# A change to a kernel

A Trainium2 kernel in Tile. Each change is traced through the code before it is run; then its result is given, and at the end why.

## The inputs

From the reference program:

~~~python
kernel_name = 'mk_macaron_d1_jaxref_r8_4bf8b1'
~~~

The reference program's inputs, by name, type and shape:

~~~text
L0_attn_x: float32 [4, 512, 256]
L0_attn_Wq: float32 [256, 256]
L0_attn_bq: float32 [256]
L0_attn_Wk: float32 [256, 256]
L0_attn_bk: float32 [256]
L0_attn_Wv: float32 [256, 256]
L0_attn_bv: float32 [256]
L0_attn_Wo: float32 [256, 256]
L0_attn_bo: float32 [256]
L0_ffn_Wg: float32 [8, 256, 256]
L0_ffn_Wu: float32 [8, 256, 256]
L0_ffn_Wd: float32 [8, 256, 256]
L0_ffn_Wr: float32 [256, 8]
L0_ffn_temperature: float32 [1]
~~~

## The kernel

This version passes the check below.

~~~python
import math
from contextlib import ExitStack
from types import SimpleNamespace
import concourse.bass as bass
import concourse.tile as tile
from concourse import mybir
from concourse.bass import IndirectOffsetOnAxis
from concourse._compat import with_exitstack
F32 = mybir.dt.float32
F16 = mybir.dt.float16
BF16 = mybir.dt.bfloat16
I32 = mybir.dt.int32
AF = mybir.ActivationFunctionType
ALU = mybir.AluOpType
AX = mybir.AxisListType
PSUM = bass.MemoryType.PSUM
DRAM = bass.MemoryType.DRAM
P = 128
B, T, D = 4, 512, 256
NT = T // P
E = 8
H, HD = 16, 16
CAP = 256
XS = 64.0
WS = 64.0
HS = 64.0
QS = 16.0
VS = 16.0
MS = QS * QS
MSHIFT = 28.0
RW = 1024.0
CENTER = 1.0 / math.e
LOWER = 0.5 - math.log(4.0 / 3.0)
UPPER = 0.5
PRI = 100
LEAD = 6
EPS = 1e-5
TINY = 1e-8
class Kern:
    def __init__(self, ctx, tc, ins, out):
        self.tc, self.nc, self.ins, self.out = tc, tc.nc, ins, out
        pool = lambda name, bufs, **kw: ctx.enter_context(tc.tile_pool(name=name, bufs=bufs, **kw))
        self.const = pool("const", 1)
        self.dram = pool("dram", 1, space=DRAM)
        self.s1 = pool("s1", 1)
        self.s2 = pool("s2", 2)
        self.s3 = pool("s3", 3)
        self.s4 = pool("s4", 8)
        self.sX = pool("sX", 3)
        self.sP = pool("sP", 8)
        self.p_gu = pool("p_gu", 3, space=PSUM)
        self.p_s = pool("p_s", 3, space=PSUM)
        self.p_av = pool("p_av", 1, space=PSUM)
        self.p_m = pool("p_m", 1, space=PSUM)
    def mark(self, label):
        pass
    def constants(self):
        nc, c = self.nc, self.const
        ones = c.tile([P, P], F16, name="ones")
        nc.gpsimd.memset(ones, 1.0)
        self.ones = ones
        ident = c.tile([P, P], F16, name="ident")
        nc.gpsimd.affine_select(ident, ones, pattern=[[1, P]], compare_op=ALU.is_equal, fill=0.0, base=0, channel_multiplier=-1)
        self.ident = ident
        ones32 = c.tile([P, P], F32, name="ones32")
        nc.gpsimd.memset(ones32, 1.0)
        ident32 = c.tile([P, P], F32, name="ident32")
        nc.gpsimd.affine_select(ident32, ones32, pattern=[[1, P]], compare_op=ALU.is_equal, fill=0.0, base=0, channel_multiplier=-1)
        self.ident32 = ident32
        tri = c.tile([P, P], F16, name="tri")
        nc.gpsimd.affine_select(tri, ones, pattern=[[1, P]], compare_op=ALU.is_gt, fill=0.0, base=0, channel_multiplier=-1)
        self.tri = tri
        causal = c.tile([P, T], BF16, name="causal")
        nc.gpsimd.memset(causal, 0.0)
        nc.gpsimd.affine_select(causal[:, T - P:T], causal[:, T - P:T], pattern=[[-1, P]], compare_op=ALU.is_ge, fill=-1e30, base=0, channel_multiplier=1)
        self.causal = causal
        maskt = c.tile([P, P], BF16, name="maskt")
        nc.gpsimd.memset(maskt, 0.0)
        nc.gpsimd.affine_select(maskt, maskt, pattern=[[1, P]], compare_op=ALU.is_ge, fill=-1e30, base=0, channel_multiplier=-1)
        self.maskt = maskt
        identb = c.tile([P, P], BF16, name="identb")
        nc.vector.tensor_copy(identb, ident)
        self.identb = identb
        iota = c.tile([P, P, E], F16, name="iota")
        nc.gpsimd.iota(iota, pattern=[[1, P], [0, E]], base=0, channel_multiplier=0, allow_small_or_imprecise_dtypes=True)
        self.iota = iota
        tok = c.tile([P, NT], F32, name="tok")
        nc.gpsimd.iota(tok, pattern=[[P, NT]], base=0, channel_multiplier=1, allow_small_or_imprecise_dtypes=True)
        self.tok = tok
        code = c.tile([P, E], F32, name="code")
        nc.gpsimd.iota(code, pattern=[[-1, E]], base=E, channel_multiplier=0, allow_small_or_imprecise_dtypes=True)
        self.code = code
        zero = c.tile([P, D], F32, name="zero")
        nc.gpsimd.memset(zero, 0.0)
        self.zero = zero
        zrow = c.tile([P, T], F16, name="zrow")
        nc.gpsimd.memset(zrow, 0.0)
        cmax = c.tile([P, E], F32, name="cmax")
        nc.gpsimd.memset(cmax, 0.0)
        self.cmax = cmax
        self.qst, self.kst = [], []
        krow = c.tile([2, 4, T], F16, name="krow")
        nc.gpsimd.memset(krow, MS)
        self.qlo = []
        for i in range(3):
            lo = self.dram.tile([8, 2 * HD, T], F16, name=f"qlo{i}")
            nc.sync.dma_start(lo[:, HD:2 * HD], zrow)
            self.qlo.append(lo)
            q = c.tile([P, 4, T], F16, name=f"qst{i}")
            k = c.tile([P, 4, T], F16, name=f"kst{i}")
            nc.gpsimd.memset(q, 0.0)
            nc.gpsimd.memset(k, 0.0)
            for j in range(2):
                nc.sync.dma_start(k[64 * j + 48:64 * j + 50], krow)
            self.qst.append(q)
            self.kst.append(k)
        self.vx = []
        for i in range(2):
            v = c.tile([P, NT * H * 17 + 15], F32, name=f"vx{i}")
            nc.gpsimd.memset(v, 1.0)
            self.vx.append(v)
    def split(self, w32, wt, scale):
        nc = self.nc
        nc.scalar.activation(wt[:, :, 0], w32, AF.Copy, scale=scale)
        nc.vector.scalar_tensor_tensor(wt[:, :, 1], w32, scale, wt[:, :, 0], op0=ALU.mult, op1=ALU.subtract)
    def load_split(self, src, name, n=D):
        w32 = self.s2.tile([P, 2, n], F32, name="f32_" + str(n))
        self.nc.sync.dma_start(w32, src.rearrange("(c p) f -> p c f", p=P))
        wt = self.const.tile([P, 2, 2, n], F16, name=name)
        self.split(w32, wt, WS)
        return wt
    def small_weights(self):
        nc, c = self.nc, self.const
        self.wr = self.load_split(self.ins["Wr"], "wr", E)
        tmp = c.tile([P, 1], F32, name="tmpr")
        nc.sync.dma_start(tmp, self.ins["temperature"].partition_broadcast(P))
        invt = c.tile([P, 1], F32, name="invt")
        nc.vector.reciprocal(invt, tmp)
        ht = c.tile([P, 1], F32, name="ht")
        nc.vector.tensor_scalar(ht, invt, 0.5 / (XS * WS), None, ALU.mult)
        self.ht = ht
    def attn_weights(self):
        nc, c = self.nc, self.const
        self.wq = self.load_split(self.ins["WqT"], "wq")
        self.wk = self.load_split(self.ins["WkT"], "wk")
        self.wv = self.load_split(self.ins["WvT"], "wv")
        self.wo = self.load_split(self.ins["WoT"], "wo")
        for n in ("bq", "bk"):
            b_ = c.tile([P, 2], F32, name=n + "0")
            nc.sync.dma_start(b_, self.ins[n].rearrange("(c p) -> p c", p=P))
            bs = c.tile([P, 2], F32, name=n + "s")
            nc.vector.tensor_scalar(bs, b_, QS, None, ALU.mult)
            setattr(self, n, bs)
        bv = c.tile([P, D], F32, name="bv")
        nc.sync.dma_start(bv, self.ins["bv"].partition_broadcast(P))
        nc.vector.tensor_scalar(bv, bv, VS, None, ALU.mult)
        self.bv = bv
        bo = c.tile([P, D], F32, name="bo")
        nc.sync.dma_start(bo, self.ins["bo"].partition_broadcast(P))
        self.bo = bo
    def ffn_weights(self, e):
        if e == 0:
            self.wg, self.wu, self.wd = [], [], []
        self.wg.append(self.load_split(self.ins["Wg"][e], f"wg{e}"))
        self.wu.append(self.load_split(self.ins["Wu"][e], f"wu{e}"))
        self.wd.append(self.load_split(self.ins["Wd"][e], f"wd{e}"))
    def layer_norm(self, x, pk):
        nc, s = self.nc, self.s2
        st = s.tile([P, NT, 6], F32, name="st")
        mv = s.tile([P, NT, 2], F32, name="mv")
        for t in range(NT):
            nc.vector.bn_stats(st[:, t, :], x[:, t, :])
        for t in range(NT):
            nc.vector.bn_aggr(mv[:, t, :], st[:, t, :])
        v = s.tile([P, NT], F32, name="ve")
        nc.vector.tensor_scalar(v, mv[:, :, 1], EPS, None, ALU.add)
        i0 = s.tile([P, NT], I32, name="i0")
        nc.vector.tensor_scalar(i0, v.bitcast(I32), 1, None, ALU.arith_shift_right)
        y = s.tile([P, NT], F32, name="y0")
        nc.vector.tensor_scalar(y.bitcast(I32), i0, -1.0, float(0x5F3759DF), ALU.mult, ALU.add)
        for i in range(3):
            a = s.tile([P, NT], F32, name="nwa")
            nc.vector.tensor_tensor(a, y, y, ALU.mult)
            b = s.tile([P, NT], F32, name="nwb")
            nc.vector.scalar_tensor_tensor(b, a, -0.5, v, op0=ALU.mult, op1=ALU.mult)
            y2 = s.tile([P, NT], F32, name="nwy")
            nc.vector.scalar_tensor_tensor(y2, b, 1.5, y, op0=ALU.add, op1=ALU.mult)
            y = y2
        rs = s.tile([P, NT], F32, name="rs")
        nc.vector.tensor_scalar(rs, y, XS, None, ALU.mult)
        nb = s.tile([P, NT], F32, name="nb")
        nc.vector.scalar_tensor_tensor(nb, mv[:, :, 0], -1.0, rs, op0=ALU.mult, op1=ALU.mult)
        xs = x
        for t in range(NT):
            nc.scalar.activation(xs[:, t, :], x[:, t, :], AF.Identity, scale=rs[:, t:t + 1], bias=nb[:, t:t + 1])
        nc.scalar.copy(pk[:, :, 0:D], xs)
        nc.vector.tensor_tensor(pk[:, :, D:2 * D], xs, pk[:, :, 0:D], ALU.subtract)
    def transposed(self, pk, name):
        xt = self.s1.tile([P, NT, 4, P], F16, name=name)
        self.nc.sync.dma_start_transpose(xt.rearrange("p t c s -> p (t c) s"), pk.rearrange("p t f -> p (t f)"))
        return xt
    def routing(self, xt, nj):
        nc, s = self.nc, self.s1
        G = [P, NT, E]
        def tl(name, shape=G, dt=F32):
            return s.tile(list(shape), dt, name=name)
        def bc(a):
            return a.unsqueeze(2).to_broadcast(G)
        lg = self.p_m.tile(G, F32, name="tp")
        for t in range(NT):
            n = 0
            for (pa, pb) in ((0, 0), (0, 1), (1, 0)):
                for c in range(2):
                    nc.tensor.matmul(lg[:, t, :], xt[:, t, 2 * pa + c, :], self.wr[:, c, pb, :], start=n == 0, stop=n == 5)
                    n += 1
        th = tl("rth")
        nc.scalar.activation(th, lg, AF.Tanh, scale=self.ht)
        inh = tl("inh")
        nc.vector.tensor_scalar(inh, th, 0.5, 0.5, ALU.mult, ALU.add)
        d0 = tl("d0")
        nc.vector.tensor_scalar(d0, inh, CENTER, None, ALU.subtract)
        dist = tl("dist")
        nc.vector.scalar_tensor_tensor(dist, d0, -1.0, d0, op0=ALU.mult, op1=ALU.max)
        ew = tl("ew")
        nc.scalar.activation(ew, dist, AF.Exp, scale=-1.0 / 0.1)
        fb = tl("fb")
        nc.scalar.activation(fb, dist, AF.Exp, scale=-1.0 / 0.3)
        z = tl("z")
        nc.vector.tensor_scalar(z, inh, LOWER, None, ALU.is_ge)
        zz = tl("zz")
        nc.vector.scalar_tensor_tensor(zz, inh, UPPER, z, op0=ALU.is_le, op1=ALU.mult)
        w = tl("w")
        nc.vector.tensor_tensor(w, ew, zz, ALU.mult)
        R = [P, NT]
        wsum = tl("wsum", R)
        nc.vector.tensor_reduce(wsum, w, AX.X, ALU.add)
        none = tl("none", R)
        nc.vector.tensor_scalar(none, wsum, TINY, None, ALU.is_lt)
        code = self.code.unsqueeze(1).to_broadcast(G)
        sel = []
        cur = fb
        for i in range(2):
            m = tl(f"m{i}", R)
            nc.vector.tensor_reduce(m, cur, AX.X, ALU.max)
            eq = tl(f"eq{i}")
            nc.vector.tensor_tensor(eq, cur, bc(m), ALU.is_equal)
            key = tl(f"key{i}")
            nc.vector.tensor_tensor(key, eq, code, ALU.mult)
            km = tl(f"km{i}", R)
            nc.vector.tensor_reduce(km, key, AX.X, ALU.max)
            se = tl(f"sel{i}")
            nc.vector.tensor_tensor(se, key, bc(km), ALU.is_equal)
            sel.append(se)
            if i == 0:
                cur = tl("fb2")
                nc.vector.scalar_tensor_tensor(cur, se, -2.0, fb, op0=ALU.mult, op1=ALU.add)
        mask = tl("mask")
        nc.vector.tensor_tensor(mask, sel[0], sel[1], ALU.add)
        fw = tl("fw")
        nc.vector.tensor_tensor(fw, fb, mask, ALU.mult)
        fs = tl("fs", R)
        nc.vector.tensor_reduce(fs, fw, AX.X, ALU.add)
        fs2 = tl("fs2", R)
        nc.vector.tensor_scalar(fs2, fs, TINY, None, ALU.max)
        fr = tl("fr", R)
        nc.vector.reciprocal(fr, fs2)
        fn = tl("fn", R)
        nc.vector.tensor_tensor(fn, fr, none, ALU.mult)
        fw2 = tl("fw2")
        nc.vector.tensor_tensor(fw2, fw, bc(fn), ALU.mult)
        wz = tl("wz")
        nc.vector.tensor_tensor(wz, w, bc(none), ALU.mult)
        wk = tl("wk_")
        nc.vector.tensor_tensor(wk, w, wz, ALU.subtract)
        wc = tl("wc")
        nc.vector.tensor_tensor(wc, wk, fw2, ALU.add)
        ws = tl("ws", R)
        nc.vector.tensor_reduce(ws, wc, AX.X, ALU.add)
        ws2 = tl("ws2", R)
        nc.vector.tensor_scalar(ws2, ws, TINY, 1.0 / RW, ALU.max, ALU.mult)
        wr = tl("wr_", R)
        nc.vector.reciprocal(wr, ws2)
        wn = tl("wn")
        nc.vector.tensor_tensor(wn, wc, bc(wr), ALU.mult)
        act = tl("act", G, F16)
        nc.vector.tensor_scalar(act, wn, 0.0, None, ALU.is_gt)
        vals = tl("vals", [P, NT, E, 3], F16)
        nc.vector.tensor_copy(vals[:, :, :, 0], bc(self.tok))
        nc.vector.tensor_copy(vals[:, :, :, 1], wn)
        nc.vector.tensor_tensor(vals[:, :, :, 2], wn, vals[:, :, :, 1], ALU.subtract)
        cnt = self.p_m.tile([P, NT + 1, E], F32, name="tp")
        nc.tensor.matmul(cnt[:, 0:NT, :], self.tri, act, start=True, stop=False)
        for k in range(1, NT):
            nc.tensor.matmul(cnt[:, k:NT, :], self.ones, act[:, 0:NT - k, :], start=False, stop=k == NT - 1)
        for t in range(NT):
            nc.tensor.matmul(cnt[:, NT, :], self.ones, act[:, t, :], start=t == 0, stop=t == NT - 1)
        tot = tl("tot", [P, E])
        nc.vector.tensor_copy(tot, cnt[:, NT, :])
        if nj == 2:
            nc.vector.tensor_tensor(self.cmax, self.cmax, tot, ALU.max)
        a = tl("pa")
        nc.vector.tensor_tensor(a, bc(self.tok), cnt[:, 0:NT, :], ALU.subtract)
        a2 = tl("pa2")
        nc.vector.tensor_tensor(a2, a, tot.unsqueeze(1).to_broadcast(G), ALU.add)
        b2 = tl("pb2")
        nc.vector.scalar_tensor_tensor(b2, a2, -1.0, cnt[:, 0:NT, :], op0=ALU.mult, op1=ALU.add)
        b3 = tl("pb3")
        nc.vector.tensor_tensor(b3, b2, act, ALU.mult)
        pos = tl("pos")
        nc.vector.tensor_tensor(pos, b3, a2, ALU.add)
        ge = [None]
        pm = pos
        for k in range(1, nj + 1 if nj < 4 else nj):
            g = tl(f"ge{k}")
            nc.vector.tensor_scalar(g, pos, float(k * P), None, ALU.is_ge)
            ge.append(g)
            if k < nj:
                q = tl(f"pm{k}")
                nc.vector.scalar_tensor_tensor(q, g, -float(P), pm, op0=ALU.mult, op1=ALU.add)
                pm = q
        rhs = tl("rhs", [P, NT, E, nj, 3], F16)
        for j in range(nj):
            mj = tl(f"mj{j}", G, F16)
            if j == 0:
                nc.vector.tensor_scalar(mj, pos, float(P), None, ALU.is_lt)
            elif j == 3:
                nc.vector.tensor_copy(mj, ge[3])
            else:
                nc.vector.tensor_tensor(mj, ge[j], ge[j + 1], ALU.subtract)
            nc.vector.tensor_tensor(rhs[:, :, :, j, :], vals, mj.unsqueeze(3).to_broadcast([P, NT, E, 3]), ALU.mult)
        pmh = tl("pmh", G, F16)
        nc.vector.tensor_copy(pmh, pm)
        lst = self.p_m.tile([P, E, nj, 3], F32, name="tp")
        for t in range(NT):
            oh = self.s2.tile([P, P, E], F16, name="oh")
            nc.vector.tensor_tensor(oh, self.iota, pmh[:, t].unsqueeze(1).to_broadcast([P, P, E]), ALU.is_equal)
            for e in range(E):
                nc.tensor.matmul(lst[:, e], oh[:, :, e], rhs[:, t, e], start=t == 0 and e == 0, stop=t == NT - 1, skip_group_check=True)
        ls = tl("ls", [P, E, nj, 3])
        nc.vector.tensor_copy(ls, lst)
        idx = self.s4.tile([P, E, nj], I32, name="idx")
        nc.vector.tensor_copy(idx, ls[:, :, :, 0])
        wv = tl("wv_", [P, E, nj])
        nc.vector.tensor_tensor(wv, ls[:, :, :, 1], ls[:, :, :, 2], ALU.add)
        wsl = self.s4.tile([P, E, nj], F32, name="wsl")
        nc.vector.tensor_scalar(wsl, wv, 0.5 / (RW * HS * WS), None, ALU.mult)
        return idx, wsl
    def gather(self, x):
        nc = self.nc
        x.xg = self.s3.tile([P, 2, 2 * D], F16, name="xg")
        for j in range(2):
            nc.gpsimd.indirect_dma_start(
                out=x.xg[:, j, :], out_offset=None, in_=x.rows[:, :],
                in_offset=IndirectOffsetOnAxis(ap=x.idx[:, x.e, x.j0 + j:x.j0 + j + 1], axis=0),
                bounds_check=T - 1, oob_is_err=True)
    def front(self, x):
        x.xe = self.s3.tile([P, 2, 4, P], F16, name="xe")
        self.nc.sync.dma_start_transpose(x.xe.rearrange("p j c s -> p (j c) s"), x.xg.rearrange("p j f -> p (j f)"))
    def mid(self, x):
        nc = self.nc
        e, xe = x.e, x.xe
        gu = []
        for wt in (self.wg[e], self.wu[e]):
            ps = self.p_gu.tile([P, 2, 2 * P], F32, name="gu")
            gu.append(ps)
            for f in range(2):
                n = 0
                for c in range(2):
                    for (pw, px) in ((0, 0), (0, 1), (1, 0)):
                        nc.tensor.matmul(ps[:, f, :], wt[:, c, pw, f * P:(f + 1) * P], xe[:, :, 2 * px + c, :], start=n == 0, stop=n == 5)
                        n += 1
        with self.tc.high_priority(PRI):
            th = self.s2.tile([P, 2, 2 * P], F32, name="th")
            nc.scalar.activation(th, gu[0], AF.Tanh, scale=0.5 / (XS * WS))
            nc.vector.scalar_tensor_tensor(th, th, 1.0, gu[0], op0=ALU.add, op1=ALU.mult)
            h32 = th
            nc.vector.scalar_tensor_tensor(h32, th, HS / (2.0 * XS * XS * WS * WS), gu[1], op0=ALU.mult, op1=ALU.mult)
            x.hh = self.s2.tile([P, 2, 2, 2 * P], F16, name="hh")
            nc.scalar.copy(x.hh[:, 0], h32)
            nc.vector.tensor_tensor(x.hh[:, 1], h32, x.hh[:, 0], ALU.subtract)
    def back(self, x):
        nc = self.nc
        e, hh = x.e, x.hh
        y = self.p_gu.tile([P, 2, D], F32, name="gu")
        for j in range(2):
            n = 0
            for f in range(2):
                for (ph, pw) in ((0, 0), (0, 1), (1, 0)):
                    nc.tensor.matmul(y[:, j, :], hh[:, ph, f, j * P:(j + 1) * P], self.wd[e][:, f, pw, :], start=n == 0, stop=n == 5)
                    n += 1
        with self.tc.high_priority(PRI):
            ys = self.s2.tile([P, 2, D], F32, name="ys")
            for j in range(2):
                nc.scalar.activation(ys[:, j, :], y[:, j, :], AF.Copy, scale=x.wsl[:, e, x.j0 + j:x.j0 + j + 1])
            for j in range(2):
                nc.gpsimd.indirect_dma_start(
                    out=x.acc[j][:, :], out_offset=IndirectOffsetOnAxis(ap=x.idx[:, e, x.j0 + j:x.j0 + j + 1], axis=0),
                    in_=ys[:, j, :], in_offset=None, bounds_check=T - 1, oob_is_err=True, compute_op=ALU.add)
    def rows3(self, a):
        return a.rearrange("(t p) d -> p t d", p=P)
    def ffn_prep(self, x, src, rows, acc, nj):
        nc = self.nc
        nc.sync.dma_start(self.rows3(acc[0]), src)
        nc.sync.dma_start(self.rows3(acc[1]), self.zero.unsqueeze(1).to_broadcast([P, NT, D]))
        pk = self.s2.tile([P, NT, 2 * D], F16, name="pk")
        self.layer_norm(x, pk)
        xt = self.transposed(pk, "xt")
        nc.sync.dma_start(self.rows3(rows), pk)
        return self.routing(xt, nj)
    def sum_acc(self, acc):
        nc = self.nc
        xa = self.sX.tile([P, NT, D], F32, name="x4")
        nc.sync.dma_start(xa, self.rows3(acc[0]))
        nc.gpsimd.dma_start(xa, self.rows3(acc[1]), accum_op=ALU.add)
        return xa
    def attn_steps(self, b, acc, then):
        nc = self.nc
        st = {}
        def start():
            self.mark(f"A{b}.start")
            x1 = self.sum_acc(acc)
            pk = self.s2.tile([P, NT, 2 * D], F16, name="pk")
            self.layer_norm(x1, pk)
            st["xt"] = self.transposed(pk, "xta")
        def values(u):
            self.mark(f"A{b}.v{u}")
            xt, vx = st["xt"], self.vx[b % 2]
            ps = self.p_s.tile([P, 2, D], F32, name="ps")
            for k in range(2):
                t = 2 * u + k
                n = 0
                for (pa, pb) in ((0, 0), (0, 1), (1, 0)):
                    for c in range(2):
                        nc.tensor.matmul(ps[:, k, :], xt[:, t, 2 * pa + c, :], self.wv[:, c, pb, :], start=n == 0, stop=n == 5)
                        n += 1
            heads = lambda a: a.rearrange("p k (h d) -> p k h d", d=HD)
            vs = vx[:, 2 * u * H * 17:2 * (u + 1) * H * 17].rearrange("p (t h d) -> p t h d", t=2, d=17)[:, :, :, 0:HD]
            nc.vector.scalar_tensor_tensor(vs, heads(ps), VS / (XS * WS), heads(self.bv.unsqueeze(1).to_broadcast([P, 2, D])), op0=ALU.mult, op1=ALU.add)
        def qk(hf):
            self.mark(f"A{b}.qk{hf}")
            xt = st["xt"]
            i = (2 * b + hf) % 3
            for wt, bias, nm in ((self.wq, self.bq, "q"), (self.wk, self.bk, "k")):
                ps = self.p_s.tile([P, T], F32, name="ps")
                n = 0
                for c in range(2):
                    for (pw, px) in ((0, 0), (0, 1), (1, 0)):
                        nc.tensor.matmul(ps, wt[:, c, pw, hf * P:(hf + 1) * P], xt[:, :, 2 * px + c, :], start=n == 0, stop=n == 5)
                        n += 1
                q32 = self.s2.tile([P, T], F32, name="f32_256")
                nc.scalar.activation(q32, ps, AF.Identity, scale=QS / (XS * WS), bias=bias[:, hf:hf + 1])
                qhl = self.s2.tile([P, 2, T], F16, name="qhl")
                nc.scalar.copy(qhl[:, 0, :], q32)
                nc.vector.tensor_tensor(qhl[:, 1, :], q32, qhl[:, 0, :], ALU.subtract)
                heads = lambda a: a.rearrange("(g j d) n -> j d g n", j=2, d=HD)
                if nm == "q":
                    stk = self.qst[i]
                    hi = self.dram.tile([P, T], F16, name=f"qh{b}{hf}")
                    nc.sync.dma_start(hi, qhl[:, 0, :])
                    lo = self.qlo[i]
                    nc.sync.dma_start(lo[:, 0:HD], qhl[:, 1, :])
                    for j in range(2):
                        for r in range(2):
                            nc.sync.dma_start(stk[64 * j + 16 * r:64 * j + 16 * r + 16], heads(hi)[j])
                        nc.sync.dma_start(stk[64 * j + 32:64 * j + 64], lo.rearrange("(g j) d n -> j d g n", j=2)[j])
                else:
                    stk = self.kst[i]
                    kd = self.dram.tile([2, P, T], F16, name=f"kd{b}{hf}")
                    nc.sync.dma_start(kd.rearrange("r p n -> p r n"), qhl)
                    for j in range(2):
                        for r, hl in enumerate((0, 1, 0)):
                            nc.sync.dma_start(stk[64 * j + 16 * r:64 * j + 16 * r + 16], heads(kd[hl])[j])
        def maxes(hf, g):
            self.mark(f"A{b}.max{hf}{g}")
            if g == 0:
                st["mx", hf] = self.s2.tile([P, NT, 2, 4], F32, name="mx")
            mx = st["mx", hf]
            i = (2 * b + hf) % 3
            q, k = self.qst[i], self.kst[i]
            def one(ps, off, g, j, t):
                n = (t + 1) * P
                r = slice(64 * j, 64 * j + 64)
                nc.tensor.matmul(ps[:, off:off + n], q[r, g, t * P:(t + 1) * P], k[r, g, 0:n], start=True, stop=True)
            def red(ps, off, g, j, t):
                n = (t + 1) * P
                junk = self.s2.tile([P, T], BF16, name="junk")
                nc.vector.tensor_tensor_reduce(junk[:, 0:n], ps[:, off:off + n], self.causal[:, T - n:T], 1.0, 0.0, ALU.add, ALU.max, mx[:, t, j, g:g + 1])
            grps = []
            for j in range(2):
                grps += [((0, g, j, 3),), ((0, g, j, 2), (384, g, j, 0))]
                if g % 2:
                    grps.append(((0, g - 1, j, 1), (256, g, j, 1)))
            for grp in grps:
                ps = self.p_s.tile([P, T], F32, name="ps")
                for a in grp:
                    one(ps, *a)
                for a in grp:
                    red(ps, *a)
        def mrows(hf):
            self.mark(f"A{b}.mr{hf}")
            mx = st["mx", hf]
            mn = self.s2.tile([P, NT, 2, 4], F32, name="mn")
            nc.vector.tensor_scalar(mn, mx, -1.0 / MS, MSHIFT, ALU.mult, ALU.add)
            mhl = self.s2.tile([P, NT, 2, 2, 4], F16, name="mhl")
            nc.vector.tensor_copy(mhl[:, :, :, 0, :], mn)
            nc.vector.tensor_tensor(mhl[:, :, :, 1, :], mn, mhl[:, :, :, 0, :], ALU.subtract)
            tm = self.p_s.tile([16, T], F16, name="ps")
            for t in range(NT):
                nc.tensor.transpose(tm[:, t * P:(t + 1) * P], mhl[:, t], self.ident)
            mt = self.s2.tile([16, T], F16, name="mt")
            nc.vector.tensor_copy(mt, tm)
            for j in range(2):
                for hl in range(2):
                    r = 8 * j + 4 * hl
                    d = 64 * j + 48 + hl
                    nc.sync.dma_start(self.qst[(2 * b + hf) % 3][d:d + 1], mt[r:r + 4, :])
        def attend(hf, gg, part):
            self.mark(f"A{b}.at{hf}{gg}{part}")
            q, k, vx = self.qst[(2 * b + hf) % 3], self.kst[(2 * b + hf) % 3], self.vx[b % 2]
            if part == 0 and hf == 0 and gg == 0:
                st["cx"] = self.s1.tile([P, NT, H, HD], F32, name="cx")
            if part == 0:
                st["av"] = self.p_av.tile([P, T], F32, name="av")
            av = st["av"]
            def scores(ps, off, i, kt):
                g, j = 2 * gg + i // 2, i % 2
                r = slice(64 * j, 64 * j + 64)
                nc.tensor.matmul(ps[:, off:off + T - kt * P], k[r, g, kt * P:(kt + 1) * P], q[r, g, kt * P:T], start=True, stop=False)
                nc.tensor.matmul(ps[:, off:off + P], self.identb, self.maskt, start=False, stop=True)
            def probs(ps):
                pe = self.sP.tile([P, T], F32, name="pe")
                nc.scalar.activation(pe, ps, AF.Exp, scale=0.25 / MS)
                return pe
            def accum(kt, ops):
                hd = 8 * hf + 4 * gg
                for i in range(4):
                    pe, off = ops[i]
                    v0 = 17 * (kt * H + hd + i)
                    nc.tensor.matmul(
                        av[32 * i:32 * i + 32, kt * P:T], vx[:, v0:v0 + 32], pe[:, off:off + T - kt * P],
                        start=kt == 0, stop=kt == 2, tile_position=(0, 32 * i))
            if part == 0:
                ops = []
                for i in range(4):
                    ps = self.p_s.tile([P, T], F32, name="ps")
                    scores(ps, 0, i, 0)
                    ops.append((probs(ps), 0))
                accum(0, ops)
            elif part == 1:
                ops = []
                for i in range(4):
                    ps = self.p_s.tile([P, T], F32, name="ps")
                    scores(ps, 0, i, 3)
                    scores(ps, P, i, 1)
                    ops.append(probs(ps))
                accum(1, [(o, P) for o in ops])
                accum(3, [(o, 0) for o in ops])
            else:
                ops = [None] * 4
                for i in range(2):
                    ps = self.p_s.tile([P, T], F32, name="ps")
                    scores(ps, 0, i, 2)
                    scores(ps, 256, i + 2, 2)
                    o = probs(ps)
                    ops[i], ops[i + 2] = (o, 0), (o, 256)
                accum(2, ops)
                ct = self.s1.tile([P, T], F32, name="ct")
                nc.scalar.copy(ct, av)
                pc = self.p_s.tile([P, NT, 4, 32], F32, name="ps")
                for t in range(NT):
                    nc.tensor.transpose(pc[:, t], ct[:, t * P:(t + 1) * P], self.ident32)
                rc = self.s2.tile([P, NT, 4], F32, name="rc")
                nc.vector.reciprocal(rc, pc[:, :, :, 16])
                hd = 8 * hf + 4 * gg
                nc.vector.tensor_tensor(st["cx"][:, :, hd:hd + 4, :], pc[:, :, :, 0:HD], rc.unsqueeze(3).to_broadcast([P, NT, 4, HD]), ALU.mult)
        def finish():
            self.mark(f"A{b}.fin")
            cx = st["cx"].rearrange("p t h d -> p t (h d)")
            pk = self.s2.tile([P, NT, 2 * D], F16, name="pk")
            nc.scalar.copy(pk[:, :, 0:D], cx)
            nc.vector.tensor_tensor(pk[:, :, D:2 * D], cx, pk[:, :, 0:D], ALU.subtract)
            st["ct"] = self.transposed(pk, "xt")
        def project():
            self.mark(f"A{b}.wo")
            ct = st["ct"]
            x1 = self.sum_acc(acc)
            nc.gpsimd.tensor_tensor(x1, x1, self.bo.unsqueeze(1).to_broadcast([P, NT, D]), ALU.add)
            x2 = self.sX.tile([P, NT, D], F32, name="x4")
            for u in range(2):
                ps = self.p_s.tile([P, 2, D], F32, name="ps")
                for k in range(2):
                    t = 2 * u + k
                    n = 0
                    for (pa, pb) in ((0, 0), (0, 1), (1, 0)):
                        for c in range(2):
                            nc.tensor.matmul(ps[:, k, :], ct[:, t, 2 * pa + c, :], self.wo[:, c, pb, :], start=n == 0, stop=n == 5)
                            n += 1
                nc.vector.scalar_tensor_tensor(x2[:, 2 * u:2 * u + 2, :], ps, 1.0 / (VS * WS), x1[:, 2 * u:2 * u + 2, :], op0=ALU.mult, op1=ALU.add)
            then(x2)
        return SimpleNamespace(start=start, qk=qk, values=values, maxes=maxes, mrows=mrows, attend=attend, finish=finish, project=project)
    def load_x(self, b):
        x = self.sX.tile([P, NT, D], F32, name="x4")
        self.nc.sync.dma_start(x, self.rows3(self.ins["x"][b]))
        return x
    def store(self, b, acc):
        r = self.sum_acc(acc)
        self.nc.sync.dma_start(self.rows3(self.out[b]), r)
    def scratch(self, tag):
        rows = self.dram.tile([T, 2 * D], F16, name="rows" + tag)
        acc = [self.dram.tile([T, D], F32, name=f"acc{tag}{j}") for j in range(2)]
        return rows, acc
@with_exitstack
def macaron_kernel(ctx: ExitStack, tc: tile.TileContext, ins, out, nb=B):
    K = Kern(ctx, tc, ins, out)
    nc = tc.nc
    K.constants()
    K.small_weights()
    F1 = [K.scratch(f"a{b}") for b in range(nb)]
    F2 = [K.scratch(f"b{b}") for b in range(nb)]
    lists = {}
    def prep1(b):
        K.mark(f"P1.{b}")
        lists[1, b] = K.ffn_prep(K.load_x(b), ins["x"][b].rearrange("(t p) d -> p t d", p=P), *F1[b], 2)
    def prep2(b, x2):
        K.mark(f"P2.{b}")
        lists[2, b] = K.ffn_prep(x2, x2, *F2[b], 2)
    units = [(1, b) for b in range(nb)] + [(2, b) for b in range(nb)]
    stream = [(u, b, e) for u, b in units for e in range(E)]
    made = {}
    def item(i):
        if i not in made:
            u, b, e = stream[i]
            x = made[i] = SimpleNamespace(e=e, j0=0)
            x.rows, x.acc = (F1 if u == 1 else F2)[b]
            x.idx, x.wsl = lists[u, b]
            K.gather(x)
        return made[i]
    def expert(i):
        u, b, e = stream[i]
        K.mark(f"X{u}{b}.{e}")
        if i == 0:
            K.front(item(0))
            K.ffn_weights(0)
        for d in (1, 2):
            if i + d < len(stream) and stream[i + d][:2] in lists:
                item(i + d)
        if u == 1 and b == 0 and e + 1 < E:
            K.ffn_weights(e + 1)
        if i + 1 < len(stream) and i + 1 in made:
            K.front(made[i + 1])
            made[i + 1].ready = True
        x = item(i)
        if i and not hasattr(x, "ready"):
            K.front(x)
        K.mid(x)
        K.back(x)
    A = [K.attn_steps(b, F1[b][1], lambda x2, b=b: prep2(b, x2)) for b in range(nb)]
    plan = [(-1.5, K.attn_weights)]
    for h in range(2 * nb):
        a, hf = A[h // 2], h % 2
        if hf == 0:
            plan.append((h + 0.05, a.start))
        plan.append((h + 0.6 - 0.4 * hf, lambda a=a, hf=hf: a.qk(hf)))
        for g in range(4):
            plan.append((h + 1.05 + 0.15 * g, lambda a=a, hf=hf, g=g: a.maxes(hf, g)))
        plan.append((h + 1.7, lambda a=a, hf=hf: a.mrows(hf)))
        if hf == 0:
            for u in range(2):
                plan.append((h + 2.0 + 0.02 * u, lambda a=a, u=u: a.values(u)))
        for gg in range(2):
            for part in range(3):
                plan.append((h + 2.1 + 0.45 * gg + 0.15 * part, lambda a=a, hf=hf, gg=gg, part=part: a.attend(hf, gg, part)))
        if hf == 1:
            plan.append((h + 2.99, a.finish))
            plan.append((h + 3.4, a.project))
    plan.sort(key=lambda s: s[0])
    main = [(1.0, lambda i=i: expert(i)) for i in range(len(stream))]
    for k in range(1, nb):
        main.insert(3 * k - 1, (0.0, lambda k=k: prep1(k)))
    prep1(0)
    if nb == 1:
        steps = main[:E] + plan + main[E:]
    else:
        lo, hi = E + nb - 1, len(main) - E - LEAD
        t0, t1 = plan[0][0], plan[-1][0]
        keyed = [(i, s) for i, s in enumerate(m[1] for m in main)]
        keyed += [(lo - 0.5 + (t - t0) / (t1 - t0) * (hi - lo), s) for t, s in plan]
        steps = sorted(keyed, key=lambda s: s[0])
    for _, s in steps:
        s()
    for b in range(nb):
        K.store(b, F2[b][1])
    general(K, nb)
def general(K, nb):
    nc = K.nc
    most = K.const.tile([P, 1], F32, name="most")
    nc.vector.tensor_reduce(most, K.cmax, AX.X, ALU.max)
    mosti = K.const.tile([P, 1], I32, name="mosti")
    nc.vector.tensor_copy(mosti, most)
    n = nc.values_load(mosti[0:1, 0:1], min_val=0, max_val=T)
    with K.tc.If(n > CAP):
        for b in range(nb):
            F1, F2 = K.scratch(f"g{b}"), K.scratch(f"h{b}")
            def ffn(x, rows, acc):
                idx, wsl = K.ffn_prep(x, x, rows, acc, NT)
                for e in range(E):
                    for j0 in range(0, NT, 2):
                        i = SimpleNamespace(e=e, j0=j0, rows=rows, acc=acc, idx=idx, wsl=wsl)
                        K.gather(i)
                        K.front(i)
                        K.mid(i)
                        K.back(i)
            ffn(K.load_x(b), *F1)
            a = K.attn_steps(b, F1[1], lambda x2: ffn(x2, *F2))
            a.start()
            for u in range(2):
                a.values(u)
            for hf in range(2):
                a.qk(hf)
                for g in range(4):
                    a.maxes(hf, g)
                a.mrows(hf)
                for gg in range(2):
                    for part in range(3):
                        a.attend(hf, gg, part)
            a.finish()
            a.project()
            K.store(b, F2[1])
_OUTS = [((B, T, D), "float32")]
def kernel(**inputs):
    import numpy as _np
    import concourse.bacc as _bacc
    import concourse.tile as _tile
    from concourse import mybir as _mybir
    from concourse.bass_utils import run_bass_kernel_spmd as _run
    lay = {
        "x": inputs["L0_attn_x"],
        "WqT": inputs["L0_attn_Wq"].T, "WkT": inputs["L0_attn_Wk"].T,
        "WvT": inputs["L0_attn_Wv"].T, "WoT": inputs["L0_attn_Wo"].T,
        "bq": inputs["L0_attn_bq"], "bk": inputs["L0_attn_bk"],
        "bv": inputs["L0_attn_bv"], "bo": inputs["L0_attn_bo"],
        "Wg": inputs["L0_ffn_Wg"], "Wu": inputs["L0_ffn_Wu"], "Wd": inputs["L0_ffn_Wd"],
        "Wr": inputs["L0_ffn_Wr"], "temperature": inputs["L0_ffn_temperature"],
    }
    nc = _bacc.Bacc("TRN2", target_bir_lowering=False, num_devices=1)
    arrays, args = {}, {}
    for name, a in lay.items():
        a = _np.ascontiguousarray(a)
        arrays[f"in_{name}_dram"] = a
        args[name] = nc.dram_tensor(f"in_{name}_dram", a.shape, _mybir.dt.from_np(a.dtype), kind="ExternalInput").ap()
    outs = []
    for i, (shape, dtype) in enumerate(_OUTS):
        dt = _mybir.dt.from_np(_np.dtype(dtype))
        outs.append(nc.dram_tensor(f"out_{i}_dram", shape, dt, kind="ExternalOutput").ap())
    with _tile.TileContext(nc) as tc:
        macaron_kernel(tc, args, outs[0])
    r = _run(nc, [arrays], core_ids=[0])
    return r.results[0]["out_0_dram"]
~~~

## The check

Each version is built for the chip and then run in the instruction-level simulator with its race detector on. The run must end, and the outputs must be finite and agree with the reference within bounds. A version can fail by a data race, a semaphore race, a deadlock, NaN or inf, wrong values, a read of memory that it has not written, or a refusal by the build. The simulator fills memory that was never written with NaN and refuses most reads of bytes that still belong to an earlier tile. Tile gives a tile its slot at its first write; tiles of one tag take their slots in the order in which the code first writes them, while other ready work may be reordered; a deadlock over slots is found when the kernel is built.

## Change 1, to the kernel above

~~~diff
--- before.py
+++ after.py
@@ -356,37 +356,39 @@
     def front(self, x):
         x.xe = self.s3.tile([P, 2, 4, P], F16, name="xe")
         self.nc.sync.dma_start_transpose(x.xe.rearrange("p j c s -> p (j c) s"), x.xg.rearrange("p j f -> p (j f)"))
-    def mid(self, x):
+    def product(self, x, wt):
+        ps = self.p_gu.tile([P, 2, 2 * P], F32, name="gu")
+        for f in range(2):
+            n = 0
+            for c in range(2):
+                for (pw, px) in ((0, 0), (0, 1), (1, 0)):
+                    self.nc.tensor.matmul(ps[:, f, :], wt[:, c, pw, f * P:(f + 1) * P], x.xe[:, :, 2 * px + c, :], start=n == 0, stop=n == 5)
+                    n += 1
+        return ps
+    def gate(self, x):
         nc = self.nc
-        e, xe = x.e, x.xe
-        gu = []
-        for wt in (self.wg[e], self.wu[e]):
-            ps = self.p_gu.tile([P, 2, 2 * P], F32, name="gu")
-            gu.append(ps)
-            for f in range(2):
-                n = 0
-                for c in range(2):
-                    for (pw, px) in ((0, 0), (0, 1), (1, 0)):
-                        nc.tensor.matmul(ps[:, f, :], wt[:, c, pw, f * P:(f + 1) * P], xe[:, :, 2 * px + c, :], start=n == 0, stop=n == 5)
-                        n += 1
+        g = self.product(x, self.wg[x.e])
         with self.tc.high_priority(PRI):
-            th = self.s2.tile([P, 2, 2 * P], F32, name="th")
-            nc.scalar.activation(th, gu[0], AF.Tanh, scale=0.5 / (XS * WS))
-            nc.vector.scalar_tensor_tensor(th, th, 1.0, gu[0], op0=ALU.add, op1=ALU.mult)
-            h32 = th
-            nc.vector.scalar_tensor_tensor(h32, th, HS / (2.0 * XS * XS * WS * WS), gu[1], op0=ALU.mult, op1=ALU.mult)
+            x.th = self.s2.tile([P, 2, 2 * P], F32, name="th")
+            nc.scalar.activation(x.th, g, AF.Tanh, scale=0.5 / (XS * WS))
+            nc.vector.scalar_tensor_tensor(x.th, x.th, 1.0, g, op0=ALU.add, op1=ALU.mult)
+    def up(self, x):
+        nc = self.nc
+        u = self.product(x, self.wu[x.e])
+        with self.tc.high_priority(PRI):
+            nc.vector.scalar_tensor_tensor(x.th, x.th, HS / (2.0 * XS * XS * WS * WS), u, op0=ALU.mult, op1=ALU.mult)
             x.hh = self.s2.tile([P, 2, 2, 2 * P], F16, name="hh")
-            nc.scalar.copy(x.hh[:, 0], h32)
-            nc.vector.tensor_tensor(x.hh[:, 1], h32, x.hh[:, 0], ALU.subtract)
+            nc.scalar.copy(x.hh[:, 0], x.th)
+            nc.vector.tensor_tensor(x.hh[:, 1], x.th, x.hh[:, 0], ALU.subtract)
     def back(self, x):
         nc = self.nc
         e, hh = x.e, x.hh
         y = self.p_gu.tile([P, 2, D], F32, name="gu")
-        for j in range(2):
-            n = 0
-            for f in range(2):
-                for (ph, pw) in ((0, 0), (0, 1), (1, 0)):
-                    nc.tensor.matmul(y[:, j, :], hh[:, ph, f, j * P:(j + 1) * P], self.wd[e][:, f, pw, :], start=n == 0, stop=n == 5)
+        n = 0
+        for (ph, pw) in ((0, 0), (0, 1), (1, 0)):
+            for j in range(2):
+                for f in range(2):
+                    nc.tensor.matmul(y[:, j, :], hh[:, ph, f, j * P:(j + 1) * P], self.wd[e][:, f, pw, :], start=n == 0, stop=n >= 10, skip_group_check=True)
                     n += 1
         with self.tc.high_priority(PRI):
             ys = self.s2.tile([P, 2, D], F32, name="ys")
@@ -633,27 +635,34 @@
             x = made[i] = SimpleNamespace(e=e, j0=0)
             x.rows, x.acc = (F1 if u == 1 else F2)[b]
             x.idx, x.wsl = lists[u, b]
-            K.gather(x)
+            x.done = set()
         return made[i]
+    def ahead(i, d):
+        i += d
+        if i < len(stream) and (not d or stream[i][:2] in lists):
+            return item(i)
+    def stage(x, name):
+        if x is not None and name not in x.done:
+            x.done.add(name)
+            getattr(K, name)(x)
     def expert(i):
         u, b, e = stream[i]
         K.mark(f"X{u}{b}.{e}")
         if i == 0:
-            K.front(item(0))
             K.ffn_weights(0)
-        for d in (1, 2):
-            if i + d < len(stream) and stream[i + d][:2] in lists:
-                item(i + d)
+        for d in (0, 1, 2):
+            stage(ahead(i, d), "gather")
+            stage(ahead(i, d), "front")
+        stage(ahead(i, 3), "gather")
         if u == 1 and b == 0 and e + 1 < E:
             K.ffn_weights(e + 1)
-        if i + 1 < len(stream) and i + 1 in made:
-            K.front(made[i + 1])
-            made[i + 1].ready = True
         x = item(i)
-        if i and not hasattr(x, "ready"):
-            K.front(x)
-        K.mid(x)
-        K.back(x)
+        stage(x, "gate")
+        if i:
+            stage(item(i - 1), "back")
+        stage(x, "up")
+        if i + 1 == len(stream) or stream[i + 1][:2] not in lists:
+            stage(x, "back")
     A = [K.attn_steps(b, F1[b][1], lambda x2, b=b: prep2(b, x2)) for b in range(nb)]
     plan = [(-1.5, K.attn_weights)]
     for h in range(2 * nb):
@@ -708,7 +717,8 @@
                         i = SimpleNamespace(e=e, j0=j0, rows=rows, acc=acc, idx=idx, wsl=wsl)
                         K.gather(i)
                         K.front(i)
-                        K.mid(i)
+                        K.gate(i)
+                        K.up(i)
                         K.back(i)
             ffn(K.load_x(b), *F1)
             a = K.attn_steps(b, F1[1], lambda x2: ffn(x2, *F2))
~~~

### Trace

1. The hunks in order.
   - `mid` is split into `product`, `gate` and `up`. Tags `gu` (3 PSUM banks), `th` (2) and `hh` (2) stay, and `th` now lives across two calls as `x.th`.
   - `back`: the three hi/lo passes become the outer loop, with one `start` for the whole tile, `stop=n >= 10` and `skip_group_check=True`.
   - `item` no longer gathers. `ahead` and `stage` are new, and a `done` set replaces `ready`.
   - `expert`: gather and front run for distances 0 to 2, and gather alone for 3 (tags `xg`, `xe`, 3 slots each). `back` of item i-1 is placed between `gate` and `up` of item i.
   - `general` calls `gate`, `up`, `back`.

2. `product`: the shapes, `start=n == 0, stop=n == 5` and the operands match the old loop. `ps` is [128, 2, 256] F32, 2048 bytes, one bank. The f=0 group is complete (n=5) before f=1 issues its `start`, which clears bits and not data. Nothing is added to f=0 afterwards. This closes.

3. `back` by hand. Pass (0,0): n=0 is j0 f0 with start, n=1 is j0 f1, n=2 is j1 f0, n=3 is j1 f1. Pass (0,1) gives n=4..7 and pass (1,0) n=8..11. The lhsT slice has 128 columns, so n=0 covers all four quadrants. The Trainium skill's PSUM page says `first_mm` clears the bits of the whole 2 KiB bank over the quadrants written. So n=0 overwrites columns 0..255, n=1 adds, n=2 finds clear bits in columns 256..511 and overwrites, and n=3 adds. All later ones add. Each j gets its six products once. With the old `start=n == 0` per j and the new interleaving, the second start would have cleared j0's bits; that is not what is written.

4. Can n=2 overtake n=0, since they write disjoint columns? If so, n=0's clear would make n=3 overwrite j1's sum. Both read `hh[:, 0]`, written by the single `nc.scalar.copy(x.hh[:, 0], x.th)`, and `wd[e][:, :, 0]`, written by one activation. Their inputs become ready together, n=0 comes first in code, and it is the first write that gives `y` its slot. The PSUM page states that matmuls complete in program order once issued. The pass needing `hh[:, 1]` is last in each chain and comes after that column range's earlier accumulations. No input of n=2 is available earlier than n=0's.

5. `stop`: j0's last matmul is n=9, while stop is set at n=10 and n=11, both on j1. Are columns 0..255 read as an unfinished group? The PSUM page reports that `last_mm` has no observable effect. In the printed code, `cnt[:, 0, :]` is written with `stop=False` only, since k=3 stops on `cnt[:, 3:NT, :]`, and is then read. `skip_group_check=True` also appears in the `lst` loop. The final instruction in the bank is a stop here too. The values are unaffected.

6. The `xg` slots. expert(0): gather 0, front 0, gather 1, front 1, gather 2, front 2, gather 3. Gather 3 takes slot 0 after front 0 has read it. A middle trip, expert(20): fronts 20 and 21 are done, front 22 is new, and gather 23 takes the slot of item 20, read by front 20 two trips earlier. expert(63): distances 1..3 fall outside `len(stream)` = 64 and return None, which `stage` ignores. This closes.

7. The `xe` slots. At expert(i), front(i+2) makes items i, i+1, i+2 live and takes the slot of i-1. Its last reader is `up(i-1)`, traced in expert(i-1), because `back` does not read `xe`. Only earlier code is waited for, so no cycle forms through the sync queue. The gpsimd queue has gather(i+3) ahead of the scatters of i-1. That gather waits for front(i), which waits for `up(i-3)`, also earlier.

8. `gu`, `th`, `hh`. First writes run g(i), y(i-1), u(i), g(i+1). g(i+1) needs g(i)'s slot, freed by the second op of `gate(i)`. y(i) needs y(i-1)'s slot, freed by its `ys` activations. u(i+1) needs u(i)'s slot, freed by the first op of `up(i)`. `th(i+1)` takes the slot of `th(i-1)`, finished in `up(i-1)`. `hh(i)` is first written after `back(i-1)` was traced, and its slot belonged to `hh(i-2)`. No wait points forward.

9. The delayed `back`: does any reader of `acc` come between expert(8b+7) and expert(8b+8)? `main` has 67 entries, with preps at indices 2, 5 and 8, so from index 9 on expert(n) is at index n+3. lo = 11, hi = 67-8-6 = 53, t0 = -1.5, and t1 = 7+3.4 = 10.4. The key is 10.5 + (t+1.5)·42/11.9.
   - `a.start` at t = 2b+0.05 gives 15.97, 23.03, 30.09 and 37.15.
   - `back` of items 7, 15, 23 and 31 runs in experts 8, 16, 24 and 32, at indices 11, 19, 27 and 35.
   Each scatter is traced before its `sum_acc`, with the narrowest margin at b=3: index 35 against 37.15. `project` is later still. This closes for all four batches.

10. Unit 2 lists: `project` at t = 2b+4.4 gives 31.32, 38.38, 45.44 and 52.50. Experts 32, 40, 48 and 56 are at indices 35, 43, 51 and 59. The distance-3 gather for item 32 is asked for in expert 29 at index 32, after 31.32. The others are asked for at indices 40, 48 and 56, also after their lists. `lists` fills in stream order, so no later item is gathered ahead of an earlier one. Each `x.idx, x.wsl` exists when `item` is made.

11. The tail: at i=63 `i + 1 == len(stream)` runs `back(63)`, and `back(62)` ran after `gate(63)`. All 64 items scatter before `K.store`. `done` prevents a second scatter or gather.

12. Scatters into `acc`: the accumulating DMAs stay on gpsimd into the same DRAM tiles, in item order 0, 1, 2. The DMA page warns that an accumulate beside another access to the same bytes loses data. Here the tile framework records each access to `x.acc[j]` and supplies the waits, and the delay changes neither destination nor issuing engine. `idx` and `wsl` have 8 slots for 8 lists, so none is replaced before the delayed `back` reads it.

13. `general`: `x.xg`, `x.xe`, `x.th` and `x.hh` are set in call order on the namespace before being read. It has no `done` and does not use `stage`. Operands of `gate` and `up`: each vector op has one PSUM tensor and one SBUF tensor. No tag or size is added.

14. Weighing: the riskiest new accesses are the shared-start bank in `back` and the `sum_acc` read of scatters delayed by one item. The first closes at `start=n == 0` covering the bank with n=2 after it; the second closes at the key arithmetic, `lo - 0.5 + (t - t0) / (t1 - t0) * (hi - lo)`. The changed summation order moves only rounding. The forecast is that the version passes.

Verdict before the run: it passes the check (chance of passing: 93 in 100).

### Result

The version passed the check.

## Why change 1 passed

A near version deadlocked:

~~~text
DeadlockException: Deadlock detected!
Tile xg_481 (needed by I-484, InstDMACopy from kernel.py::352) is waiting for a slot of tag 'xg' (without tag= or offset=, a tile's tag is its name) of pool 's3' (bufs=3); all of that tag's slots are held by xg_445, xg_452, xg_459.
Tile vals_6157 (needed by I-6158, InstTensorCopy from kernel.py::288) is waiting for a slot of tag 'vals' (without tag= or offset=, a tile's tag is its name) of pool 's1' (bufs=1); all of that tag's slots are held by vals_4649.
If the tiles on a line above must be live at the same time, raise bufs= for their tag or give some of them another tag.
  line 767, in kernel: with _tile.TileContext(nc) as tc:
~~~

From that version to this one:

~~~diff
--- before.py
+++ after.py
@@ -651,12 +651,10 @@
         if i == 0:
             K.ffn_weights(0)
-        for d in (1, 2, 3):
+        for d in (0, 1, 2):
             stage(ahead(i, d), "gather")
+            stage(ahead(i, d), "front")
+        stage(ahead(i, 3), "gather")
         if u == 1 and b == 0 and e + 1 < E:
             K.ffn_weights(e + 1)
-        for d in (0, 1, 2):
-            x = ahead(i, d)
-            stage(x, "gather")
-            stage(x, "front")
         x = item(i)
         stage(x, "gate")
~~~

The easiest place to break is the three-slot `xg` rotation in `expert`. The fourth gather must not be the one that the first transpose needs. The passing loop `for d in (0, 1, 2):` does "gather" then "front" for each item, and only then `stage(ahead(i, 3), "gather")`. At expert(0) the first writes are gathers 0, 1, 2, 3, and gather 3 waits only for front 0, already traced.

The near version gathered `for d in (1, 2, 3):` first, filling all three slots with items 1, 2, 3, and asked for item 0's gather afterwards. Item 0's `xg` then waits for front 1, 2 or 3. Tiles of one tag are first written in code order, so `xe` of item 1 cannot be written before `xe` of item 0, and that needs the missing gather.

The message gives the wait: `xg_481` waits while `xg_445, xg_452, xg_459` hold tag 'xg' with bufs=3. Likely these are item 0 and items 1, 2, 3; the message does not name items. The `vals` line is likely a consequence. The slot order rule comes from the check's text; the held slots come from the message.

The cycle was found at build, so nothing reached a chip.

The trace in hindsight. Step 6 decided it, by writing out gather 0, front 0, gather 1, front 1, gather 2, front 2, gather 3; step 7 closed the `xe` and gpsimd order beside it. Step 14 ranked other accesses as riskiest.

Step 13 is false: "each vector op has one PSUM tensor and one SBUF tensor". The last one in `up`, `nc.vector.tensor_tensor(x.hh[:, 1], x.th, x.hh[:, 0], ALU.subtract)`, reads two SBUF tensors and no PSUM.

Recounted and right: 67 entries, lo 11, hi 53, 37.15 against index 35, and 52.50 against index 56.

The pass settles, for the simulator, the shared `start` in `back` and the stop placement of step 5. How a chip behaves there is not run.

To carry over. When prefetch depth is raised to or past a tag's `bufs`, list that tag's first writes in code order for the first trip. Check that each one beyond `bufs` waits only for a reader whose own inputs and slots come earlier in that order.
